# A change to a kernel

A Trainium2 kernel in raw Bass. Each change is traced through the code before it is run; then its result is given, and at the end why.

## The inputs

From the reference program:

~~~python
kernel_name = 'mk_adj_preln_d2_adj_r2_a414c7'
~~~

The reference program's inputs, by name, type and shape:

~~~text
x: float32 [32, 256, 384]
adj: float32 [32, 256, 256]
L0_gnn_W_left: float32 [2, 384, 384]
L0_gnn_W_right: float32 [2, 384, 384]
L0_gnn_W_lin: float32 [2, 384, 384]
L0_gnn_b_lin: float32 [2, 384]
L0_gnn_ln_a: float32 [2, 384]
L0_gnn_ln_b: float32 [2, 384]
L1_gnn_Wq: float32 [384, 384]
L1_gnn_Wk: float32 [384, 384]
L1_gnn_Wv: float32 [384, 384]
L1_gnn_bv: float32 [384]
L1_gnn_Wo: float32 [384, 384]
L1_gnn_bo: float32 [384]
~~~

## The kernel

This version passes the check below. Parts that the changes do not touch are left out, as marked.

~~~python
from contextlib import ExitStack
import concourse.bass as bass
from concourse import mybir
F32 = mybir.dt.float32
F32R = mybir.dt.float32r
ALU = mybir.AluOpType
ACT = mybir.ActivationFunctionType
AX = mybir.AxisListType
P = 128
GRAPHS, NODES, H = 32, 256, 384
LAYERS, HEADS = 2, 12
D = H // HEADS
KC = H // P
NB = NODES // P
HPC = P // D
PAIRS = HEADS * NB // 2
PPC = PAIRS // KC
# ... lines 18 to 21 left out
TILE = {"T": 0, "G": NB, "H": NB + KC, "U": 2 * NB + KC, "X": 3 * NB + KC}
LAYER_TILES = 4 * NB + KC
# ... lines 24 to 67 stand in the diff
        def sb(name, shape, dt=F32):
            return ctx.enter_context(nc.sbuf_tensor(name, shape, dt))
        def bank(name):
            return ctx.enter_context(nc.psum_tensor(name, [P, 512], F32))
        passed = ctx.enter_context(nc.semaphore("passed"))
        class Count:
            def __init__(self, name, per, first=0, unit=1):
                self.sem = ctx.enter_context(nc.semaphore(name))
                self.per, self.first, self.unit = per, first, unit
            def at(self, n, k):
                return n * (self.per * self.unit) + (k - self.first * self.per) * self.unit
            def due(self, n, k):
                value = self.at(n, k)
                return not isinstance(value, int) or value > 0
# ... lines 82 to 86 left out
        b_v = sb("b_v", [P, H])
        b_o = sb("b_o", [P, H])
# ... lines 89 to 95 stand in the diff
        hT_hi = sb("hT_hi", [P, KC, NODES], F32R)
        hT_lo = sb("hT_lo", [P, KC, NODES], F32R)
        g_hi = sb("g_hi", [P, KC, 2 * NODES], F32R)
        g_lo = sb("g_lo", [P, KC, 2 * NODES], F32R)
# ... lines 100 to 102 left out
        x1 = sb("x1", [P, NB, H])
# ... lines 104 to 112 left out
        adj_c = sb("adj_c", [P, NB, NODES])
        c_stats = sb("c_stats", [P, NB, 6])
# ... lines 115 to 120 stand in the diff
        qk_hi = sb("qk_hi", [P, 2, NODES], F32R)
        qk_lo = sb("qk_lo", [P, 2, NODES], F32R)
        q_stack = sb("q_stack", [P, 2, HPC, NODES], F32R)
        k_stack = sb("k_stack", [P, 2, HPC, NODES], F32R)
        v = sb("v", [P, NB, H])
        neg_t = sb("neg_t", [P, 2, 2, NODES])
        neg_max = sb("neg_max", [P, 2 * PAIRS])
        any_t = sb("any_t", [P, 2 * PAIRS])
        row_sum = sb("row_sum", [P, 2 * PAIRS])
        inv_sum = sb("inv_sum", [P, 2 * PAIRS])
# ... lines 131 to 143 stand in the diff
        pieces = [(k, c) for k in WEIGHTS for c in range(KC)]
        stages = [prob_t[:, :, :, :].rearrange("p a b c -> p (a b c)")[:, i * H:(i + 1) * H] for i in range(5)]
# ... lines 146 to 150 left out
        xres_loaded = Count("xres_loaded", 1, unit=16)
# ... lines 152 to 154 left out
        out_stored = Count("out_stored", 1, first=1, unit=16)
# ... lines 156 to 160 left out
        gnn_full = Count("gnn_full", GNN_TILES)
# ... lines 162 to 172 left out
        h_next = Count("h_next", LAYERS * NB)
        c_chain = Count("c_chain", 5, first=1)
# ... lines 175 to 182 stand in the diff
        score_free = Count("score_free", PAIRS, first=1)
        any_ready = Count("any_ready", PAIRS, first=1)
        prob_ready = Count("prob_ready", PAIRS, first=1)
        pT_full = Count("pT_full", PAIRS, first=1)
# ... lines 187 to 189 left out
        scale_spread = Count("scale_spread", KC, first=1)
# ... lines 191 to 194 left out
            return t, gnn_bank[t % GNN_BANKS]
        def gnn_before(t):
# ... lines 197 to 205 stand in the diff
            eng.wait_ge(vec_loaded.sem, 16 * 8)
        block = ctx.enter_context(nc.Block())
        @block.sync
        def _(sp):
            def load_piece(i):
                if i >= len(stages):
                    sp.wait_ge(piece_lo, i - len(stages) + 1)
                k, c = pieces[i]
                sp.dma_start(stages[i % len(stages)], w[WEIGHTS.index(k), c * P:(c + 1) * P, :])\
# ... lines 215 to 221 stand in the diff
                sp.dma_start(adj_n[:, :, :], adj[n].rearrange("(s p) j -> p s j", p=P)).then_inc(adjn_loaded.sem, 16)
                if att_ready.due(n, 0):
# ... lines 224 to 233 stand in the diff
                if score_full.due(n, (PAIRS - PAIRS, 2 * PPC - PAIRS, PPC)[c]):
                    sp.wait_ge(score_full.sem, score_full.at(n, (PAIRS - PAIRS, 2 * PPC - PAIRS, PPC)[c]))
                    sp.sem_inc(passed, 1)
                for d in range(P // D):
                    for i, (stack, part) in enumerate(((q_stack, (qk_hi, qk_lo)[d % 2]),
# ... lines 239 to 264 stand in the diff
            for i, t in enumerate([b_lin[0], b_lin[1], ln_a[0], ln_a[1], ln_b[0], ln_b[1], b_v, b_o]):
# ... lines 266 to 282 stand in the diff
        def _(pool):
            def build_masks(n):
                pool.wait_ge(adjn_loaded.sem, adjn_loaded.at(n, 1))
                pool.sem_inc(passed, 1)
                pool.wait_ge(adjt_loaded.sem, adjt_loaded.at(n, 1))
                pool.sem_inc(passed, 1)
                if gnn_free.due(n, TILE["U"] + NB + LAYER_TILES - GNN_TILES):
                    pool.wait_ge(gnn_free.sem, gnn_free.at(n, TILE["U"] + NB + LAYER_TILES - GNN_TILES))
                    pool.sem_inc(passed, 1)
                for b in range(NB):
# ... lines 293 to 297 left out
                    last = pool.affine_select(out=mask[:, b, 2 * P:3 * P], in_=adj_n[:, b, b * P:(b + 1) * P],
                                              compare_op=ALU.is_ge, fill=0.0, base=-1, pattern=[[1, P]],
                                              channel_multiplier=-1)
# ... lines 301 to 313 stand in the diff
                            pool.tensor_tensor(acc[:, s, :], x1[:, s, :], b_o[:, :], ALU.add)\
                                .then_inc(acc_ready.sem, 1)
                    elif kind == "T" and step[1] == 0:
                        build_masks(n)
                    elif kind == "E":
                        _, l, j = step
                        pool.wait_ge(u_exp.sem, u_exp.at(n, NB * l + j + 1))
                        pool.tensor_tensor(att[:, j, 0:NODES], att[:, j, 0:NODES], adj_tr[:, j, :], ALU.mult)\
                            .then_inc(att_ready.sem, 1)
                    elif kind == "X":
                        _, l, s = step
                        pool.wait_ge(z_stats.sem, z_stats.at(n, 2 * (NB * l + s) + 2))
                        pool.tensor_tensor(std[:, s:s + 1], mean_var[:, s, 1:2], power[:, 0, 0:1], ALU.pow)\
                            .then_inc(z_std.sem, 1)
                    elif kind == "LNX":
                        ln_x(n + 1)
# ... lines 330 to 335 left out
            pool.memset(ident[:, :], 0.0).then_inc(consts, 1)
            pool.wait_ge(consts, 4)
            pool.affine_select(out=ident[:, :], in_=ident[:, :], compare_op=ALU.not_equal, fill=1.0, base=0,
# ... lines 339 to 350 stand in the diff
                k, c = pieces[i]
                act.wait_ge(piece_loaded[i % len(stages)], 16 * (i // len(stages) + 1))
                act.activation(w_hi[k][:, c, :], stages[i % len(stages)], ACT.Copy).then_inc(piece_hi, 1)
            def transposed_hi(n, l, s):
                t, tile = gnn_tile("T", l, s)
# ... lines 356 to 363 stand in the diff
                    if kind == "T":
                        for s in range(NB):
                            transposed_hi(n, step[1], s)
                    elif kind == "G":
                        _, l, c = step
                        t, tile = gnn_tile("G", l, c)
                        act.wait_ge(gnn_full.sem, gnn_full.at(n, t + 1))
                        act.activation(g_hi[:, c, :], tile[:, :], ACT.Copy).then_inc(gnn_hi.sem, 1)
                    elif kind == "E":
                        _, l, j = step
                        act.wait_ge(u_masked.sem, u_masked.at(n, NB * l + j + 1))
# ... lines 375 to 390 stand in the diff
                            act.wait_ge(spread[1].sem, spread[1].at(n, SPREAD_DMAS))
# ... lines 392 to 399 stand in the diff
                        if pT_full.due(n, k - 1):
                            act.wait_ge(pT_full.sem, pT_full.at(n, k - 1))
                        for i in range(2):
                            col = 2 * k + i
                            ins = act.activation(prob[:, k % 2, i, :], neg_t[:, k % 2, i, :], ACT.Exp,
                                                 bias=neg_max[:, col:col + 1], scale=-1.0,
                                                 accum_out=row_sum[:, col:col + 1])
                        ins.then_inc(prob_ready.sem, 1)
                    elif kind == "P":
# ... lines 409 to 441 stand in the diff
                k, c = pieces[i]
# ... lines 443 to 445 left out
            def pre_norm_stats(n, src, st, mv, var, chain):
                for s in range(NB):
                    dve.bn_stats(st[:, s, :], src[:, s, :]).then_inc(chain.sem, 1)
                for s in range(NB):
                    dve.wait_ge(chain.sem, chain.at(n, s + 1))
                    dve.sem_inc(passed, 1)
# ... lines 452 to 462 left out
            def lo_relu(dst, tile, hi, cols, free):
                dve.scalar_tensor_tensor(out=dst[:, :, cols], in0=tile[:, 0:H].rearrange("p (c m) -> p c m", c=KC),
                                         scalar=0.0, in1=hi[:, :, cols].bitcast(F32),
                                         op0=ALU.max, op1=ALU.subtract).then_inc(free.sem, 1)
            def gnn_norm_stats(n, l, s):
                t, tile = gnn_tile("X", l, s)
# ... lines 469 to 480 left out
            def gnn_norm_finish(n, l, s):
                t, _ = gnn_tile("X", l, s)
# ... lines 483 to 485 left out
                dve.scalar_tensor_tensor(out=rstd[:, s:s + 1], in0=std[:, s:s + 1], scalar=(H / (H - 1.0)) ** 0.5,
                                         in1=eps_sum[:, s:s + 1], op0=ALU.mult, op1=ALU.add).then_inc(z_den.sem, 1)
# ... lines 488 to 493 left out
                if l < LAYERS - 1:
                    fin.then_inc(h_next.sem, 1)
                else:
# ... lines 497 to 507 stand in the diff
                    if kind == "CLN":
                        if h_next.due(n, 0):
                            dve.wait_ge(h_next.sem, h_next.at(n, 0))
# ... lines 511 to 518 stand in the diff
                    elif kind == "T":
                        l = step[1]
                        for s in range(NB):
                            _, tile = gnn_tile("T", l, s)
                            dve.wait_ge(gnn_hi.sem, gnn_hi.at(n, SPLITS * l + s + 1))
                            lo_relu(hT_lo, tile, hT_hi, node_cols(s), gnn_free)
                    elif kind == "G":
                        _, l, c = step
                        _, tile = gnn_tile("G", l, c)
# ... lines 528 to 530 left out
                    elif kind == "H":
                        _, l, s = step
                        t, tile = gnn_tile("H", l, s)
                        dve.wait_ge(gnn_full.sem, gnn_full.at(n, t + 1))
                        dve.tensor_tensor(h_lin[:, s, 0:H], tile[:, 0:H], b_lin[l][:, :], ALU.add)\
                            .then_inc(gnn_free.sem, 1)
                    elif kind == "U":
                        _, l, j = step
                        t, tile = gnn_tile("U", l, j)
                        i = NB * l + j
                        dve.wait_ge(gnn_full.sem, gnn_full.at(n, t + 1))
# ... lines 542 to 549 left out
                    elif kind == "XN":
                        gnn_norm_finish(n, *step[1:])
# ... lines 552 to 574 stand in the diff
                        dve.wait_ge(adjc_loaded.sem, adjc_loaded.at(n, 1))
                        dve.sem_inc(passed, 1)
                        if prob_ready.due(n, k - 1):
                            dve.wait_ge(prob_ready.sem, prob_ready.at(n, k - 1))
                            dve.sem_inc(passed, 1)
                        dve.wait_ge(score_full.sem, score_full.at(n, k + 1))
                        dve.sem_inc(passed, 1)
                        for i in range(2):
                            col = 2 * k + i
                            ins = dve.tensor_tensor_reduce(neg_t[:, k % 2, i, :],
                                                           score_bank[k % 2][:, i * NODES:(i + 1) * NODES],
# ... lines 586 to 591 stand in the diff
                    elif kind == "R":
                        c = step[1]
                        cols = slice(2 * PPC * c, 2 * PPC * (c + 1))
                        dve.wait_ge(prob_ready.sem, prob_ready.at(n, PPC * (c + 1)))
                        dve.reciprocal(inv_sum[:, cols], row_sum[:, cols]).then_inc(inv_ready.sem, 1)
                        dve.wait_ge(inv_ready.sem, inv_ready.at(n, c + 1))
                        dve.wait_ge(any_ready.sem, any_ready.at(n, PPC * (c + 1)))
                        dve.scalar_tensor_tensor(out=row_scale[:, cols], in0=any_t[:, cols], scalar=0.0,
                                                 in1=inv_sum[:, cols], op0=ALU.is_gt, op1=ALU.mult)\
# ... lines 601 to 634 stand in the diff
                terms = [(c, a, b) for c in range(chunks) for a, b in ((0, 0), (0, 1), (1, 0))]
                for i, (c, a, b) in enumerate(terms):
                    ins = pe.matmul(dst, stationary(a, c), moving(b, c), start=i == 0, stop=i == len(terms) - 1)
# ... lines 638 to 645 stand in the diff
                        for s in range(NB):
                            t, tile = gnn_tile("T", l, s)
                            if l == 0:
                                pe.wait_ge(x_normed.sem, x_normed.at(n, s + 1))
                            else:
                                pe.wait_ge(h_next.sem, h_next.at(n, NB * (l - 1) + s + 1))
# ... lines 652 to 656 left out
                            ins.then_inc(gnn_full.sem, 1)
                    elif kind == "G":
                        _, l, c = step
                        t, tile = gnn_tile("G", l, c)
                        if c == 0:
                            pe.wait_ge(gnn_free.sem, gnn_free.at(n, gnn_tile("T", l, NB - 1)[0] + 1))
# ... lines 663 to 673 left out
                        t, tile = gnn_tile("H", l, s)
# ... lines 675 to 678 left out
                    elif kind == "U":
                        _, l, j = step
                        t, tile = gnn_tile("U", l, j)
                        if j == 0:
                            pe.wait_ge(gnn_free.sem, gnn_free.at(n, gnn_tile("G", l, KC - 1)[0] + 1))
# ... lines 684 to 686 left out
                        product(tile[:, 0:3 * P], lambda a, k: hT[a][:, k, node_cols(j)],
                                lambda b, k: gT[b][:, k, first:first + 3 * P]).then_inc(gnn_full.sem, 1)
                    elif kind == "X":
                        _, l, s = step
                        t, tile = gnn_tile("X", l, s)
                        pe.wait_ge(att_ready.sem, att_ready.at(n, NB * (l + 1)))
                        pe.wait_ge(gnn_free.sem, gnn_free.at(n, gnn_tile("H", l, NB - 1)[0] + 1))
                        if gnn_free.due(n, gnn_before(t) + 1):
                            pe.wait_ge(gnn_free.sem, gnn_free.at(n, gnn_before(t) + 1))
                        for j in range(NB):
                            at = (s if j == 0 else 1 - s) * P
                            ins = pe.matmul(tile[:, 0:H + 1], att[:, j, at:at + P], h_lin[:, j, 0:H + 1],
# ... lines 699 to 733 stand in the diff
                        c, qb, pr = k // PPC, k % PPC // 2, k % 2
                        if k % PPC == 0:
# ... lines 736 to 739 left out
                        for i in range(2):
                            g = 2 * pr + i
                            ins = pe.matmul(score_bank[k % 2][:, i * NODES:(i + 1) * NODES],
                                            q_stack[:, c % 2, g, at:at + P], k_stack[:, c % 2, g, :],
                                            start=True, stop=True)
                        ins.then_inc(score_full.sem, 1)
                    elif kind == "P":
# ... lines 747 to 750 left out
                        for b in range(NB):
                            for i in range(2):
                                at = (2 * b + i) * P
                                ins = pe.transpose(pT_bank[:, at:at + P], prob[:, k % 2, i, b * P:(b + 1) * P], ident[:, :])
# ... lines 755 to 793 stand in the diff
    from concourse.bass_utils import run_bass_kernel_spmd
# ... lines 795 to 817 left out
~~~

## The check

Each version is built for the chip and then run in the instruction-level simulator with its race detector on. The run must end, and the outputs must be finite and agree with the reference within bounds. A version can fail by a data race, a semaphore race, a deadlock, NaN or inf, wrong values, a read of memory that it has not written, or a refusal by the build. The simulator fills memory that was never written with NaN and refuses most reads of bytes that still belong to an earlier tile.

## Change 1, to the kernel above

~~~diff
--- before.py
+++ after.py
@@ -24,44 +24,44 @@
 GNN_TILES = LAYERS * LAYER_TILES
 GNN_BANKS = 3
 SPLITS = NB + KC
-PROJ = {("CT", 0): 0, ("CT", 1): 1, ("QK", 0): 2, ("QK", 1): 3, ("V", 0): 4, ("V", 1): 5, ("QK", 2): 6,
-        ("O", 0): 7, ("O", 1): 8, ("O", 2): 9, ("Y", 0): 10, ("Y", 1): 11}
-PROJ_TILES = len(PROJ)
+PROJ = {("CT", 0): 0, ("CT", 1): 1, ("QK", 0): 2, ("QK", 1): 3, ("V", 0): 4, ("V", 1): 5, ("QK", 2): 6}
+OUT = {("O", 0): 0, ("O", 1): 1, ("O", 2): 2, ("Y", 0): 3, ("Y", 1): 4}
 PROJ_SPLIT = {("CT", 0): 0, ("CT", 1): 1, ("QK", 0): 2, ("QK", 1): 3, ("QK", 2): 4}
 GNN_W = ["left0", "right0", "lin0", "left1", "right1", "lin1"]
 WEIGHTS = GNN_W + ["q", "k", "v", "o"]
 FIRST_WEIGHTS = 3
 SPREAD_DMAS = 2 * P // D
-def attention_step(k):
-    return ([("S", k)] if k < PAIRS else []) + ([("P", k - 1)] if k else []) + ([("EX", k)] if k < PAIRS else [])
 ORDER = (
-    [("CLN",), ("T", 0), ("G", 0, 0), ("CNORM",), ("G", 0, 1), ("CT",), ("G", 0, 2), ("QK", 0), ("H", 0, 0),
-     ("QK", 1), ("H", 0, 1), ("U", 0, 0), ("E", 0, 0), ("U", 0, 1), ("E", 0, 1), ("V", 0)]
-    + attention_step(0) + [("V", 1)] + attention_step(1)
-    + [("X", 0, 0), ("X", 0, 1), ("XN", 0, 0), ("QK", 2), ("XN", 0, 1)]
-    + attention_step(2) + attention_step(3) + [("T", 1), ("G", 1, 0)]
-    + attention_step(4) + [("G", 1, 1), ("R", 0), ("O", 0)]
-    + attention_step(5) + [("G", 1, 2)]
-    + attention_step(6) + [("H", 1, 0)]
-    + attention_step(7) + [("H", 1, 1)]
-    + attention_step(8) + [("R", 1), ("O", 1), ("U", 1, 0), ("E", 1, 0)]
-    + attention_step(9) + [("U", 1, 1), ("E", 1, 1), ("LNX",)]
-    + attention_step(10) + attention_step(11)
-    + [("X", 1, 0), ("X", 1, 1), ("XN", 1, 0), ("XN", 1, 1)]
-    + attention_step(12) + [("R", 2), ("O", 2), ("Y", 0), ("Y", 1)]
+    ("T", 0), ("CLN",), ("last", "S", 10), ("G", 0, 0), ("last", "EX", 10), ("CNORM",), ("G", 0, 1),
+    ("last", "A", 10), ("CT", 0), ("last", "P", 10), ("CT", 1), ("last", "S", 11), ("QK", 0), ("last", "EX", 11),
+    ("G", 0, 2), ("last", "A", 11), ("last", "P", 11), ("H", 0, 0), ("last", "R", 2), ("H", 0, 1), ("last", "O", 2),
+    ("U", 0, 0), ("E", 0, 0), ("U", 0, 1), ("E", 0, 1), ("ACC",),
+    ("S", 0), ("last", "Y", 0), ("EX", 0), ("QK", 1), ("A", 0), ("P", 0),
+    ("S", 1), ("X", 0, 0), ("EX", 1), ("X", 0, 1), ("XN", 0, 0), ("XN", 0, 1), ("last", "Y", 1), ("A", 1), ("P", 1),
+    ("S", 2), ("V", 0), ("EX", 2), ("V", 1), ("A", 2), ("P", 2), ("T", 1),
+    ("S", 3), ("G", 1, 0), ("EX", 3), ("G", 1, 1), ("A", 3), ("P", 3),
+    ("S", 4), ("R", 0), ("G", 1, 2), ("EX", 4), ("O", 0), ("A", 4), ("P", 4),
+    ("S", 5), ("H", 1, 0), ("EX", 5), ("QK", 2), ("A", 5), ("P", 5),
+    ("S", 6), ("H", 1, 1), ("EX", 6), ("U", 1, 0), ("E", 1, 0), ("A", 6), ("P", 6),
+    ("S", 7), ("U", 1, 1), ("EX", 7), ("E", 1, 1), ("A", 7), ("P", 7),
+    ("S", 8), ("R", 1), ("LNX",), ("EX", 8), ("O", 1), ("X", 1, 0), ("A", 8), ("P", 8),
+    ("S", 9), ("X", 1, 1), ("EX", 9), ("XN", 1, 0), ("XN", 1, 1), ("A", 9), ("P", 9),
 )
 GNN_STEPS = {"T", "G", "H", "U", "E", "X", "XN"}
 NEXT_STEPS = {"LNX"}
-def steps_of(gnn, attention, following):
+def steps_of(n, gnn=True, attention=True, last=True, following=True):
     for s in ORDER:
-        if s[0] in GNN_STEPS:
+        if s[0] == "last":
+            if last:
+                yield n - 1, s[1:]
+        elif s[0] in GNN_STEPS:
             if gnn:
-                yield s
+                yield n, s
         elif s[0] in NEXT_STEPS:
             if following:
-                yield s
+                yield n, s
         elif attention:
-            yield s
+            yield n, s
 def build(nc, x, adj, adj_t, w, vec, out):
     ctx = ExitStack()
     with ctx:
@@ -89,7 +89,6 @@
         ident = sb("ident", [P, P])
         power = sb("power", [P, 2, NB])
         x_in = sb("x_in", [P, NB, H])
-        x_res = sb("x_res", [P, NB, H])
         adj_n = sb("adj_n", [P, NB, NODES])
         adj_tr = sb("adj_tr", [P, NB, NODES])
         mask = sb("mask", [P, NB, 3 * P])
@@ -115,6 +114,7 @@
         c_mv = sb("c_mv", [P, NB, 2])
         c_var = sb("c_var", [P, NB])
         c_rstd = sb("c_rstd", [P, NB])
+        c_norm = sb("c_norm", [P, NB, H])
         acc = sb("acc", [P, NB, H])
         cT_hi = sb("cT_hi", [P, KC, NODES], F32R)
         cT_lo = sb("cT_lo", [P, KC, NODES], F32R)
@@ -131,13 +131,12 @@
         row_scale = sb("row_scale", [P, 2 * PAIRS])
         prob = sb("prob", [P, 2, 2, NODES])
         prob_t = sb("prob_t", [P, NB, HPC, NODES])
-        c_norm = prob_t[:, 0, 0:3, :].rearrange("p a b -> p (a b)").rearrange("p (s h) -> p s h", s=NB)
         scale_t = sb("scale_t", [P, NODES])
         o_raw = sb("o_raw", [P, NODES])
         oT_hi = sb("oT_hi", [P, KC, NODES], F32R)
         oT_lo = sb("oT_lo", [P, KC, NODES], F32R)
         gnn_bank = [bank(f"gnn_bank{i}") for i in range(GNN_BANKS)]
-        proj_bank = [bank(f"proj_bank{i}") for i in range(2)]
+        proj_bank, out_bank = bank("proj_bank"), bank("out_bank")
         score_bank = [bank(f"score_bank{i}") for i in range(2)]
         pT_bank = bank("pT_bank")
         vec_loaded = Count("vec_loaded", 0)
@@ -175,8 +174,10 @@
         c_rstd_ready = Count("c_rstd_ready", 1, first=1)
         c_normed = Count("c_normed", NB, first=1)
         acc_ready = Count("acc_ready", NB, first=1)
-        proj_full = Count("proj_full", PROJ_TILES, first=1)
-        proj_free = Count("proj_free", PROJ_TILES, first=1)
+        proj_full = Count("proj_full", len(PROJ), first=1)
+        proj_free = Count("proj_free", len(PROJ), first=1)
+        out_full = Count("out_full", len(OUT), first=1)
+        out_free = Count("out_free", len(OUT), first=1)
         proj_hi = Count("proj_hi", len(PROJ_SPLIT), first=1)
         spread = [Count("spread0", 2 * SPREAD_DMAS, first=1, unit=16), Count("spread1", SPREAD_DMAS, first=1, unit=16)]
         score_full = Count("score_full", PAIRS, first=1)
@@ -197,9 +198,6 @@
             if t >= GNN_BANKS:
                 return t - GNN_BANKS
             return max(u for u in range(GNN_TILES) if u % GNN_BANKS == t) - GNN_TILES
-        def proj_tile(*key):
-            t = PROJ[key]
-            return t, proj_bank[t % 2]
         def node_cols(s):
             return slice((NB - 1 - s) * P, (NB - s) * P)
         def vec_loaded_all(eng):
@@ -215,7 +213,7 @@
                     .then_inc(piece_loaded[i % len(stages)], 16)
             def load_x(n):
                 sp.dma_start(x_in[:, :, :], x[n].rearrange("(s p) h -> p s h", p=P)).then_inc(x_loaded.sem, 16)
-            def load_graph(n):
+            def load_adj(n):
                 if mask_ready.due(n, 0):
                     sp.wait_ge(mask_ready.sem, mask_ready.at(n, 0))
                     sp.sem_inc(passed, 1)
@@ -224,10 +222,13 @@
                     sp.wait_ge(att_ready.sem, att_ready.at(n, 0))
                     sp.sem_inc(passed, 1)
                 sp.dma_start(adj_tr[:, :, :], adj_t[n].rearrange("s p j -> p s j")).then_inc(adjt_loaded.sem, 16)
-                if h_next.due(n, 0):
-                    sp.wait_ge(h_next.sem, h_next.at(n, 0))
+            def load_residual(n):
+                if acc_ready.due(n, NB):
+                    sp.wait_ge(acc_ready.sem, acc_ready.at(n, NB))
                     sp.sem_inc(passed, 1)
-                sp.dma_start(x_res[:, :, :], x[n].rearrange("(s p) h -> p s h", p=P)).then_inc(xres_loaded.sem, 16)
+                    sp.wait_ge(c_normed.sem, c_normed.at(n, NB))
+                    sp.sem_inc(passed, 1)
+                sp.dma_start(x1[:, :, :], x[n].rearrange("(s p) h -> p s h", p=P)).then_inc(xres_loaded.sem, 16)
             def stack_parts(n, c):
                 sp.wait_ge(proj_free.sem, proj_free.at(n, PROJ["QK", c] + 1))
                 sp.sem_inc(passed, 1)
@@ -239,26 +240,30 @@
                                                        (k_stack, (qk_hi, qk_lo)[d // 2]))):
                         sp.dma_start(stack[d * D:(d + 1) * D, c % 2, :, :].bitcast(F32), part[:, i, :].bitcast(F32))\
                             .then_inc(spread[c % 2].sem, 16)
-            def iteration(n, gnn, attention, following):
+            def iteration(n, gnn=True, attention=True, last=True, following=True):
+                if gnn:
+                    load_adj(n)
+                if following:
+                    sp.wait_ge(gnn_full.sem, gnn_full.at(n, NB))
+                    sp.sem_inc(passed, 1)
+                    load_x(n + 1)
                 if attention:
                     if score_free.due(n, 0):
                         sp.wait_ge(score_free.sem, score_free.at(n, 0))
                         sp.sem_inc(passed, 1)
                     sp.dma_start(adj_c[:, :, :], adj[n - 1].rearrange("(s p) j -> p s j", p=P))\
                         .then_inc(adjc_loaded.sem, 16)
+                    stack_parts(n, 0)
+                if last:
+                    sp.wait_ge(out_free.sem, out_free.at(n - 1, len(OUT)))
+                    sp.sem_inc(passed, 1)
+                    sp.dma_start(out[n - 2].rearrange("(s p) h -> p s h", p=P), acc[:, :, :])\
+                        .then_inc(out_stored.sem, 16)
                 if gnn:
-                    load_graph(n)
-                if following:
-                    sp.wait_ge(gnn_full.sem, gnn_full.at(n, NB))
-                    sp.sem_inc(passed, 1)
-                    load_x(n + 1)
+                    load_residual(n)
                 if attention:
-                    for c in range(KC):
-                        stack_parts(n, c)
-                    sp.wait_ge(proj_free.sem, proj_free.at(n, PROJ_TILES))
-                    sp.sem_inc(passed, 1)
-                    sp.dma_start(out[n - 1].rearrange("(s p) h -> p s h", p=P), acc[:, :, :])\
-                        .then_inc(out_stored.sem, 16)
+                    stack_parts(n, 1)
+                    stack_parts(n, 2)
             load_x(0)
             for i in range(len(stages)):
                 load_piece(i)
@@ -266,17 +271,19 @@
                 sp.dma_start(t[:, :], vec[i:i + 1, :].to_broadcast([P, H])).then_inc(vec_loaded.sem, 16)
             for i in range(len(stages), FIRST_WEIGHTS * KC):
                 load_piece(i)
-            load_graph(0)
+            load_adj(0)
+            load_residual(0)
             for i in range(FIRST_WEIGHTS * KC, len(pieces)):
                 load_piece(i)
             sp.wait_ge(gnn_full.sem, gnn_full.at(0, NB))
             sp.sem_inc(passed, 1)
             load_x(1)
-            iteration(1, True, True, True)
+            iteration(1, last=False)
             with sp.Fori(2, GRAPHS - 1) as n:
-                iteration(n, True, True, True)
-            iteration(GRAPHS - 1, True, True, False)
-            iteration(GRAPHS, False, True, False)
+                iteration(n)
+            iteration(GRAPHS - 1, following=False)
+            iteration(GRAPHS, gnn=False, following=False)
+            iteration(GRAPHS + 1, gnn=False, attention=False, following=False)
             sp.wait_ge(out_stored.sem, out_stored.at(GRAPHS, 1))
             sp.sem_inc(passed, 1)
         @block.gpsimd
@@ -301,13 +308,14 @@
                     if b < NB - 1:
                         last.then_inc(mask_part.sem, 1)
                 last.then_inc(mask_ready.sem, 1)
-            def iteration(n, gnn, attention, following):
-                for step in steps_of(gnn, attention, following):
+            def iteration(n, **graphs):
+                for n, step in steps_of(n, **graphs):
                     kind = step[0]
                     if kind == "CLN":
                         pool.wait_ge(c_chain.sem, c_chain.at(n, 5))
                         pool.tensor_tensor(c_rstd[:, :], c_var[:, :], power[:, 1, :], ALU.pow)\
                             .then_inc(c_rstd_ready.sem, 1)
+                    elif kind == "ACC":
                         if out_stored.due(n, 0):
                             pool.wait_ge(out_stored.sem, out_stored.at(n, 0))
                         for s in range(NB):
@@ -339,12 +347,13 @@
                                pattern=[[-1, P]], channel_multiplier=1).then_inc(consts, 1)
             vec_loaded_all(pool)
             ln_x(0)
-            iteration(0, True, False, True)
-            iteration(1, True, True, True)
+            iteration(0, attention=False, last=False)
+            iteration(1, last=False)
             with pool.Fori(2, GRAPHS - 1) as n:
-                iteration(n, True, True, True)
-            iteration(GRAPHS - 1, True, True, False)
-            iteration(GRAPHS, False, True, False)
+                iteration(n)
+            iteration(GRAPHS - 1, following=False)
+            iteration(GRAPHS, gnn=False, following=False)
+            iteration(GRAPHS + 1, gnn=False, attention=False, following=False)
         @block.scalar
         def _(act):
             def split_piece(i):
@@ -356,8 +365,8 @@
                 act.wait_ge(gnn_full.sem, gnn_full.at(n, t + 1))
                 act.activation(hT_hi[:, :, node_cols(s)], tile[:, 0:H].rearrange("p (c m) -> p c m", c=KC), ACT.Relu)\
                     .then_inc(gnn_hi.sem, 1)
-            def iteration(n, gnn, attention, following):
-                for step in steps_of(gnn, attention, following):
+            def iteration(n, **graphs):
+                for n, step in steps_of(n, **graphs):
                     if later_pieces:
                         split_piece(later_pieces.pop(0))
                     kind = step[0]
@@ -375,16 +384,14 @@
                         act.activation(att[:, j, 0:NODES], att[:, j, 0:NODES], ACT.Exp, scale=float(H) ** -0.5)\
                             .then_inc(u_exp.sem, 1)
                     elif kind == "CT":
-                        for s in range(NB):
-                            t, tile = proj_tile("CT", s)
-                            act.wait_ge(proj_full.sem, proj_full.at(n, t + 1))
-                            act.activation(cT_hi[:, :, s * P:(s + 1) * P],
-                                           tile[:, 0:H].rearrange("p (c m) -> p c m", c=KC), ACT.Relu)\
-                                .then_inc(proj_hi.sem, 1)
+                        s = step[1]
+                        act.wait_ge(proj_full.sem, proj_full.at(n, PROJ[step] + 1))
+                        act.activation(cT_hi[:, :, s * P:(s + 1) * P],
+                                       proj_bank[:, 0:H].rearrange("p (c m) -> p c m", c=KC), ACT.Relu)\
+                            .then_inc(proj_hi.sem, 1)
                     elif kind == "QK":
                         c = step[1]
-                        t, tile = proj_tile("QK", c)
-                        act.wait_ge(proj_full.sem, proj_full.at(n, t + 1))
+                        act.wait_ge(proj_full.sem, proj_full.at(n, PROJ[step] + 1))
                         if c == 1:
                             act.wait_ge(spread[0].sem, spread[0].at(n, SPREAD_DMAS))
                         elif c == 2:
@@ -392,8 +399,8 @@
                         else:
                             if spread[0].due(n, 0):
                                 act.wait_ge(spread[0].sem, spread[0].at(n, 0))
-                        act.activation(qk_hi[:, 0, :], tile[:, 0:NODES], ACT.Copy, scale=0.5 * float(H) ** -0.5)
-                        act.activation(qk_hi[:, 1, :], tile[:, NODES:2 * NODES], ACT.Copy).then_inc(proj_hi.sem, 1)
+                        act.activation(qk_hi[:, 0, :], proj_bank[:, 0:NODES], ACT.Copy, scale=0.5 * float(H) ** -0.5)
+                        act.activation(qk_hi[:, 1, :], proj_bank[:, NODES:2 * NODES], ACT.Copy).then_inc(proj_hi.sem, 1)
                     elif kind == "EX":
                         k = step[1]
                         act.wait_ge(score_free.sem, score_free.at(n, k + 1))
@@ -409,33 +416,28 @@
                         k = step[1]
                         c, qb, pr = k // PPC, k % PPC // 2, k % 2
                         act.wait_ge(pT_full.sem, pT_full.at(n, k + 1))
-                        if k % PPC == 0:
-                            if c:
-                                act.wait_ge(proj_full.sem, proj_full.at(n, PROJ["O", c - 1] + 1))
-                            else:
-                                act.wait_ge(proj_full.sem, proj_full.at(n, PROJ["CT", 1] + 1))
+                        if k % PPC == 0 and out_full.due(n, OUT["O", (c - 1) % KC] + 1 - (0 if c else len(OUT))):
+                            act.wait_ge(out_full.sem, out_full.at(n, OUT["O", (c - 1) % KC] + 1 - (0 if c else len(OUT))))
                         act.activation(prob_t[:, :, 2 * pr:2 * pr + 2, qb * P:(qb + 1) * P],
                                        pT_bank[:, :].rearrange("p (a b m) -> p a b m", a=NB, b=2), ACT.Copy)\
                             .then_inc(pT_free.sem, 1)
                     elif kind == "O":
-                        c = step[1]
-                        t, tile = proj_tile("O", c)
-                        act.wait_ge(proj_full.sem, proj_full.at(n, t + 1))
-                        if c:
-                            act.wait_ge(proj_free.sem, proj_free.at(n, PROJ["O", c - 1] + 1))
-                        else:
-                            if proj_free.due(n, PROJ["O", KC - 1] + 1 - PROJ_TILES):
-                                act.wait_ge(proj_free.sem, proj_free.at(n, PROJ["O", KC - 1] + 1 - PROJ_TILES))
-                        act.activation(scale_t[:, :], tile[:, NODES:2 * NODES], ACT.Copy).then_inc(scale_spread.sem, 1)
+                        act.wait_ge(out_full.sem, out_full.at(n, OUT[step] + 1))
+                        before = OUT[step] if step[1] else OUT["O", KC - 1] + 1 - len(OUT)
+                        if out_free.due(n, before):
+                            act.wait_ge(out_free.sem, out_free.at(n, before))
+                        act.activation(scale_t[:, :], out_bank[:, NODES:2 * NODES], ACT.Copy)\
+                            .then_inc(scale_spread.sem, 1)
             later_pieces = list(range(FIRST_WEIGHTS * KC, len(pieces)))
             for i in range(FIRST_WEIGHTS * KC):
                 split_piece(i)
-            iteration(0, True, False, True)
-            iteration(1, True, True, True)
+            iteration(0, attention=False, last=False)
+            iteration(1, last=False)
             with act.Fori(2, GRAPHS - 1) as n:
-                iteration(n, True, True, True)
-            iteration(GRAPHS - 1, True, True, False)
-            iteration(GRAPHS, False, True, False)
+                iteration(n)
+            iteration(GRAPHS - 1, following=False)
+            iteration(GRAPHS, gnn=False, following=False)
+            iteration(GRAPHS + 1, gnn=False, attention=False, following=False)
         @block.vector
         def _(dve):
             def split_piece(i):
@@ -497,11 +499,10 @@
                     fin.then_inc(z_part.sem, 1)
                     dve.wait_ge(z_part.sem, z_part.at(n, s + 1))
                     dve.wait_ge(xres_loaded.sem, xres_loaded.at(n, 1))
-                    dve.wait_ge(acc_ready.sem, acc_ready.at(n, NB))
-                    dve.scalar_tensor_tensor(out=x1[:, s, :], in0=z[:, s, :], scalar=0.0, in1=x_res[:, s, :],
+                    dve.scalar_tensor_tensor(out=x1[:, s, :], in0=z[:, s, :], scalar=0.0, in1=x1[:, s, :],
                                              op0=ALU.max, op1=ALU.add).then_inc(h_next.sem, 1)
-            def iteration(n, gnn, attention, following):
-                for step in steps_of(gnn, attention, following):
+            def iteration(n, **graphs):
+                for n, step in steps_of(n, **graphs):
                     if later_pieces:
                         split_piece(later_pieces.pop(0))
                     kind = step[0]
@@ -511,8 +512,6 @@
                         pre_norm_stats(n, x1, c_stats, c_mv, c_var, c_chain)
                     elif kind == "CNORM":
                         dve.wait_ge(c_rstd_ready.sem, c_rstd_ready.at(n, 1))
-                        if proj_full.due(n, PROJ["O", KC - 1] + 1 - PROJ_TILES):
-                            dve.wait_ge(proj_full.sem, proj_full.at(n, PROJ["O", KC - 1] + 1 - PROJ_TILES))
                         for s in range(NB):
                             dve.tensor_scalar(c_norm[:, s, :], x1[:, s, :], c_mv[:, s, 0:1], c_rstd[:, s:s + 1],
                                               ALU.subtract, ALU.mult).then_inc(c_normed.sem, 1)
@@ -552,23 +551,19 @@
                     elif kind == "LNX":
                         ln_x(n + 1)
                     elif kind == "CT":
-                        for s in range(NB):
-                            _, tile = proj_tile("CT", s)
-                            dve.wait_ge(proj_hi.sem, proj_hi.at(n, s + 1))
-                            lo_relu(cT_lo, tile, cT_hi, slice(s * P, (s + 1) * P), proj_free)
+                        s = step[1]
+                        dve.wait_ge(proj_hi.sem, proj_hi.at(n, PROJ_SPLIT[step] + 1))
+                        lo_relu(cT_lo, proj_bank, cT_hi, slice(s * P, (s + 1) * P), proj_free)
                     elif kind == "QK":
-                        c = step[1]
-                        _, tile = proj_tile("QK", c)
-                        dve.wait_ge(proj_hi.sem, proj_hi.at(n, PROJ_SPLIT["QK", c] + 1))
-                        dve.scalar_tensor_tensor(out=qk_lo[:, 0, :], in0=tile[:, 0:NODES], scalar=0.5 * float(H) ** -0.5,
+                        dve.wait_ge(proj_hi.sem, proj_hi.at(n, PROJ_SPLIT[step] + 1))
+                        dve.scalar_tensor_tensor(out=qk_lo[:, 0, :], in0=proj_bank[:, 0:NODES], scalar=0.5 * float(H) ** -0.5,
                                                  in1=qk_hi[:, 0, :].bitcast(F32), op0=ALU.mult, op1=ALU.subtract)
-                        dve.tensor_tensor(qk_lo[:, 1, :], tile[:, NODES:2 * NODES], qk_hi[:, 1, :].bitcast(F32),
+                        dve.tensor_tensor(qk_lo[:, 1, :], proj_bank[:, NODES:2 * NODES], qk_hi[:, 1, :].bitcast(F32),
                                           ALU.subtract).then_inc(proj_free.sem, 1)
                     elif kind == "V":
                         s = step[1]
-                        t, tile = proj_tile("V", s)
-                        dve.wait_ge(proj_full.sem, proj_full.at(n, t + 1))
-                        dve.tensor_tensor(v[:, s, :], tile[:, 0:H], b_v[:, :], ALU.add).then_inc(proj_free.sem, 1)
+                        dve.wait_ge(proj_full.sem, proj_full.at(n, PROJ[step] + 1))
+                        dve.tensor_tensor(v[:, s, :], proj_bank[:, 0:H], b_v[:, :], ALU.add).then_inc(proj_free.sem, 1)
                     elif kind == "S":
                         k = step[1]
                         qb = k % PPC // 2
@@ -586,6 +581,8 @@
                                                            adj_c[:, qb, :], -2.0, BIG, ALU.add, ALU.min,
                                                            neg_max[:, col:col + 1])
                         ins.then_inc(score_free.sem, 1)
+                    elif kind == "A":
+                        k = step[1]
                         dve.wait_ge(score_free.sem, score_free.at(n, k + 1))
                         dve.tensor_reduce(any_t[:, 2 * k:2 * k + 2], neg_t[:, k % 2, :, :], AX.X, ALU.max,
                                           apply_absolute_value=True).then_inc(any_ready.sem, 1)
@@ -601,34 +598,33 @@
                             .then_inc(scale_ready.sem, 1)
                     elif kind == "O":
                         c = step[1]
-                        _, tile = proj_tile("O", c)
                         dve.wait_ge(scale_spread.sem, scale_spread.at(n, c + 1))
-                        dve.tensor_tensor(o_raw[:, :], tile[:, 0:NODES], scale_t[:, :], ALU.mult)\
-                            .then_inc(proj_free.sem, 1)
-                        dve.wait_ge(proj_free.sem, proj_free.at(n, PROJ["O", c] + 1))
+                        dve.tensor_tensor(o_raw[:, :], out_bank[:, 0:NODES], scale_t[:, :], ALU.mult)\
+                            .then_inc(out_free.sem, 1)
+                        dve.wait_ge(out_free.sem, out_free.at(n, OUT[step] + 1))
                         dve.tensor_copy(oT_hi[:, c, :], o_raw[:, :]).then_inc(o_part.sem, 1)
                         dve.wait_ge(o_part.sem, o_part.at(n, c + 1))
                         dve.tensor_tensor(oT_lo[:, c, :], o_raw[:, :], oT_hi[:, c, :].bitcast(F32), ALU.subtract)\
                             .then_inc(o_split.sem, 1)
                     elif kind == "Y":
                         s = step[1]
-                        t, tile = proj_tile("Y", s)
-                        dve.wait_ge(proj_full.sem, proj_full.at(n, t + 1))
+                        dve.wait_ge(out_full.sem, out_full.at(n, OUT[step] + 1))
                         dve.wait_ge(acc_ready.sem, acc_ready.at(n, NB))
-                        dve.tensor_tensor(acc[:, s, :], tile[:, 0:H], acc[:, s, :], ALU.add)\
-                            .then_inc(proj_free.sem, 1)
+                        dve.tensor_tensor(acc[:, s, :], out_bank[:, 0:H], acc[:, s, :], ALU.add)\
+                            .then_inc(out_free.sem, 1)
             dve.wait_ge(consts, 5)
             ln_x(0)
             later_pieces = list(range(FIRST_WEIGHTS * KC, len(pieces)))
             for i in range(FIRST_WEIGHTS * KC):
                 split_piece(i)
             vec_loaded_all(dve)
-            iteration(0, True, False, True)
-            iteration(1, True, True, True)
+            iteration(0, attention=False, last=False)
+            iteration(1, last=False)
             with dve.Fori(2, GRAPHS - 1) as n:
-                iteration(n, True, True, True)
-            iteration(GRAPHS - 1, True, True, False)
-            iteration(GRAPHS, False, True, False)
+                iteration(n)
+            iteration(GRAPHS - 1, following=False)
+            iteration(GRAPHS, gnn=False, following=False)
+            iteration(GRAPHS + 1, gnn=False, attention=False, following=False)
         @block.tensor
         def _(pe):
             def product(dst, stationary, moving, chunks=KC):
@@ -638,8 +634,8 @@
                 return ins
             hT, cT, gT, oT = (hT_hi, hT_lo), (cT_hi, cT_lo), (g_hi, g_lo), (oT_hi, oT_lo)
             wt = (w_hi, w_lo)
-            def iteration(n, gnn, attention, following):
-                for step in steps_of(gnn, attention, following):
+            def iteration(n, **graphs):
+                for n, step in steps_of(n, **graphs):
                     kind = step[0]
                     if kind == "T":
                         l = step[1]
@@ -699,35 +695,32 @@
                                             start=j == 0, stop=j == NB - 1)
                         ins.then_inc(gnn_full.sem, 1)
                     elif kind == "CT":
-                        for s in range(NB):
-                            t, tile = proj_tile("CT", s)
-                            pe.wait_ge(c_normed.sem, c_normed.at(n, s + 1))
-                            if proj_free.due(n, t - 1):
-                                pe.wait_ge(proj_free.sem, proj_free.at(n, t - 1))
-                            for c in range(KC):
-                                ins = pe.transpose(tile[:, c * P:(c + 1) * P], c_norm[:, s, c * P:(c + 1) * P],
-                                                   ident[:, :])
-                            ins.then_inc(proj_full.sem, 1)
+                        s = step[1]
+                        pe.wait_ge(c_normed.sem, c_normed.at(n, s + 1))
+                        if proj_free.due(n, PROJ[step]):
+                            pe.wait_ge(proj_free.sem, proj_free.at(n, PROJ[step]))
+                        for c in range(KC):
+                            ins = pe.transpose(proj_bank[:, c * P:(c + 1) * P], c_norm[:, s, c * P:(c + 1) * P],
+                                               ident[:, :])
+                        ins.then_inc(proj_full.sem, 1)
                     elif kind == "QK":
                         c = step[1]
-                        t, tile = proj_tile("QK", c)
-                        if proj_free.due(n, t - 1):
-                            pe.wait_ge(proj_free.sem, proj_free.at(n, t - 1))
+                        if proj_free.due(n, PROJ[step]):
+                            pe.wait_ge(proj_free.sem, proj_free.at(n, PROJ[step]))
                         if c == 0:
                             pe.wait_ge(proj_free.sem, proj_free.at(n, PROJ["CT", NB - 1] + 1))
                             if isinstance(n, int) and n == 1:
                                 pe.wait_ge(piece_lo, len(pieces))
                         for i, key in enumerate(("q", "k")):
-                            ins = product(tile[:, i * NODES:(i + 1) * NODES],
+                            ins = product(proj_bank[:, i * NODES:(i + 1) * NODES],
                                           lambda a, k: wt[a][key][:, k, c * P:(c + 1) * P],
                                           lambda b, k: cT[b][:, k, :])
                         ins.then_inc(proj_full.sem, 1)
                     elif kind == "V":
                         s = step[1]
-                        t, tile = proj_tile("V", s)
-                        if proj_free.due(n, t - 1):
-                            pe.wait_ge(proj_free.sem, proj_free.at(n, t - 1))
-                        product(tile[:, 0:H], lambda a, k: cT[a][:, k, s * P:(s + 1) * P],
+                        if proj_free.due(n, PROJ[step]):
+                            pe.wait_ge(proj_free.sem, proj_free.at(n, PROJ[step]))
+                        product(proj_bank[:, 0:H], lambda a, k: cT[a][:, k, s * P:(s + 1) * P],
                                 lambda b, k: wt[b]["v"][:, k, :]).then_inc(proj_full.sem, 1)
                     elif kind == "S":
                         k = step[1]
@@ -755,39 +748,38 @@
                         ins.then_inc(pT_full.sem, 1)
                     elif kind == "O":
                         c = step[1]
-                        t, tile = proj_tile("O", c)
                         pe.wait_ge(scale_ready.sem, scale_ready.at(n, c + 1))
                         pe.wait_ge(pT_free.sem, pT_free.at(n, PPC * (c + 1)))
                         pe.wait_ge(proj_free.sem, proj_free.at(n, PROJ["V", NB - 1] + 1))
-                        if proj_free.due(n, t - 1):
-                            pe.wait_ge(proj_free.sem, proj_free.at(n, t - 1))
+                        if out_free.due(n, OUT[step]):
+                            pe.wait_ge(out_free.sem, out_free.at(n, OUT[step]))
                         for b in range(NB):
                             for g in range(HPC):
                                 head = HPC * c + g
-                                pe.matmul(tile[g * D:(g + 1) * D, 0:NODES], v[:, b, head * D:(head + 1) * D],
+                                pe.matmul(out_bank[g * D:(g + 1) * D, 0:NODES], v[:, b, head * D:(head + 1) * D],
                                           prob_t[:, b, g, :], start=b == 0, stop=b == NB - 1)
                         for qb in range(NB):
                             for g in range(HPC):
                                 col = 2 * PPC * c + HPC * qb + g
-                                ins = pe.matmul(tile[g * D:(g + 1) * D, NODES + qb * P:NODES + (qb + 1) * P],
+                                ins = pe.matmul(out_bank[g * D:(g + 1) * D, NODES + qb * P:NODES + (qb + 1) * P],
                                                 row_scale[:, col:col + 1].to_broadcast([P, D]), ident[:, :],
                                                 start=True, stop=True)
-                        ins.then_inc(proj_full.sem, 1)
+                        ins.then_inc(out_full.sem, 1)
                     elif kind == "Y":
                         s = step[1]
-                        t, tile = proj_tile("Y", s)
                         pe.wait_ge(o_split.sem, o_split.at(n, KC))
-                        if proj_free.due(n, t - 1):
-                            pe.wait_ge(proj_free.sem, proj_free.at(n, t - 1))
-                        product(tile[:, 0:H], lambda a, k: oT[a][:, k, s * P:(s + 1) * P],
-                                lambda b, k: wt[b]["o"][:, k, :]).then_inc(proj_full.sem, 1)
+                        if out_free.due(n, OUT[step]):
+                            pe.wait_ge(out_free.sem, out_free.at(n, OUT[step]))
+                        product(out_bank[:, 0:H], lambda a, k: oT[a][:, k, s * P:(s + 1) * P],
+                                lambda b, k: wt[b]["o"][:, k, :]).then_inc(out_full.sem, 1)
             pe.wait_ge(consts, 5)
-            iteration(0, True, False, True)
-            iteration(1, True, True, True)
+            iteration(0, attention=False, last=False)
+            iteration(1, last=False)
             with pe.Fori(2, GRAPHS - 1) as n:
-                iteration(n, True, True, True)
-            iteration(GRAPHS - 1, True, True, False)
-            iteration(GRAPHS, False, True, False)
+                iteration(n)
+            iteration(GRAPHS - 1, following=False)
+            iteration(GRAPHS, gnn=False, following=False)
+            iteration(GRAPHS + 1, gnn=False, attention=False, following=False)
 def kernel(**inputs):
     import numpy as np
     import concourse.bacc as bacc
~~~

### Trace

1. Hunks in order.
   - Constants: `PROJ` keeps 7 tiles, new `OUT` has 5, `attention_step` goes, `ORDER` is rewritten with `("last", ...)`, and `steps_of` yields graph and step.
   - Buffers: `x_res` removed, `c_norm` becomes its own [P, 2, 384], and the two `proj_bank`s become `proj_bank` and `out_bank`.
   - Semaphores: `proj_full/free` have per=7; new `out_full/out_free` have per=5.
   - SP: `load_adj`, `load_residual` (DMA into `x1`), `iteration` reordered, the store moved one iteration later, one more trailing iteration.
   - Pool: `ACC` split out of `CLN`, later in the order.
   - ACT: CT/QK/P/O retargeted to the new banks and counts.
   - DVE: the residual is added in place from `x1`, the `acc_ready` wait before it goes, the `CNORM` wait on `proj_full` goes, and `A` is split from `S`.
   - PE: CT, QK, V use `proj_bank`; O, Y use `out_bank`.

2. Space and banks. `x_res` and `c_norm` are both 2*384*4 = 3072 bytes per partition, so SBUF is neutral. PSUM holds 3 gnn + 1 proj + 1 out + 2 score + 1 pT = 8 banks, the eight banks per partition that the Trainium skill gives. It fits.

3. Tile order. `ORDER` runs CT0, CT1, QK0, QK1, V0, V1, QK2, matching `PROJ` 0..6. For OUT, one body runs O2, Y0, Y1 of n-1, then O0, O1 of n; across bodies this is 0,1,2,3,4. PE waits `proj_free.at(n, PROJ[step])`, which is every earlier tile, so the single bank is drained before each reuse. The counts agree.

4. Does removal of the `CNORM` wait or of the CT wait in ACT's `P` expose `prob_t`? `c_norm` no longer lies in `prob_t`. At n=1, `out_full.at(1, 2+1-5)` = 5-2-5 = -2, so no wait is issued. The weight stages in `prob_t` are done by then: PE waits `piece_lo, len(pieces)` before QK0 at n=1, and P waits `pT_full` from PE later. For c = 0 at later n, P waits for O2 of n-1, the last reader of that `prob_t`. Closed by those two waits.

5. Does the residual DMA clobber `x1`? The readers of the finished `x1` are CLN and CNORM on DVE and ACC on Pool. `load_residual` waits `acc_ready.at(n, NB)` and `c_normed.at(n, NB)`. At n=0 both are skipped, since at(0,2) = 0; nothing has used `x1` yet. XN of layer 1 waits `xres_loaded.at(n, 1)` = 16(n+1), which counts loads 0..n. Reading and writing `x1` elementwise in one VectorE operation at identical addresses is the same pattern for input and output. Ordered.

6. Does splitting `A` from `S` let `neg_t` be overwritten? S(k+2) rewrites slot k%2 after `prob_ready.at(n, k+1)`, which covers EX(k), and after A(k+1)'s wait on `score_free.at(n, k+2)`, which S(k+1), issued after A(k) on the same DVE queue, raises. That holds across the wrap too: last A 10 and A 11 precede S0 and S1.

7. Score stacks: `stack_parts(n, 0)` waits for `score_full.at(n, 0)` = 12(n-1), met by last S 11 in body n. S0 of n follows it in `ORDER`, so that dependency runs forward.

8. Next the store and `ACC`. SP: `if last:` waits `out_free.at(n - 1, len(OUT))` and then stores `out[n - 2]`. Pool: `out_stored.due(n, 0)` leads to `pool.wait_ge(out_stored.sem, out_stored.at(n, 0))`, with per=1, first=1, unit=16, so the value is 16(n-1).
   - n=1: value 0, no wait; `iteration(1, last=False)` has no store.
   - n=2, first loop trip: value 16. The first store ever issued is the one in SP's iteration(2), that of `out[0]`.
   - n=17: value 256, and stores from iterations 2..17 number 16. Again the store of the same iteration is needed.
   - n=32: value 496, 31 stores through iteration 32.
   The final `out_stored.at(32, 1)` = 512 matches 32 stores in iterations 2..33.

9. Can that store happen while Pool stands at ACC? For n=2 SP needs `out_free` at 5 + 5 - 5 = 5. Its increments come from DVE: O0 and O1 in body 1, then last O2, last Y0 and last Y1 in body 2. The fifth is last Y 1. DVE must therefore reach `("last", "Y", 1)` in body 2 with Pool stopped at ACC.

10. DVE's order in body 2 after ACC's place is: S0, last Y 0, QK1, A0, S1, X 0 0, X 0 1, XN 0 0, XN 0 1, then last Y 1. Last Y 0 gets through on `acc_ready.at(1, 2)` = 2, made in body 1. XN calls `gnn_norm_finish`, which reads `in0=std[:, s:s + 1]`. The writer of `std` is Pool: `pool.tensor_tensor(std[:, s:s + 1], mean_var[:, s, 1:2], power[:, 0, 0:1], ALU.pow)` with `.then_inc(z_std.sem, 1)`, in Pool's X step.

11. Where is Pool's X step? `ORDER` has `("E", 0, 1), ("ACC",), ("S", 0), ...` and then `("X", 0, 0)`. The Pool loop walks `steps_of` in that order, so X 0 0 of graph 2 comes after ACC. A wait placed on Pool ahead of X's instruction holds it back; the Trainium skill describes each engine as one instruction stream with its own sequencer.

12. Does DVE really wait for `z_std` before reading `std`? Lines 483 to 485, directly before the read, are left out. `z_std` is incremented only for that read, and `std` is a single buffer refilled for every graph and layer by another engine; without a wait the starting kernel would have an unordered Pool write and DVE read there, yet it passes its race detector. A wait by DVE on Pool's X follows from that.

13. The cycle at n=2: Pool at ACC needs store 1; SP's store needs `out_free` 5; that needs DVE's last Y 1; DVE stands earlier at XN 0 0 for Pool's `z_std`; Pool gives that only after ACC. Could some other increment release it? `out_stored` is raised only by SP's store, `out_free` only by DVE's O and Y, `z_std` only by Pool's X. Nothing breaks it. In the passing code the acc addition stood in CLN, and its store belonged to the preceding iteration, so no such loop existed.

14. Could another fault precede it? Bodies 0 and 1 run with `last=False`; ACC does not wait there, and steps 2 to 7 found their accesses ordered. Engine legality holds: PE alone writes the new banks, ACT and DVE read them, and Pool touches only SBUF.

15. Weighing: the cycle is reached on every schedule in the first loop trip, with semaphore values fixed by program order. No earlier race or refusal was found. The forecast is that the run stops with Pool, SP and DVE waiting on one another.

Verdict before the run: it deadlocks (chance of passing: 4 in 100).

### Result

The version deadlocked.

~~~text
DeadlockException: Deadlock detected!
simulate(): machine quiescent with 25 timeline(s) still parked — deadlock:
  core 0 I-1950: parked on SemWait { wait: SyncWait { sync_type: semaphore, id: 128, ant_name: Some("z_std"), wait_mode: sem_ge_reg, wait_value: None, wait_reg: Some("DVE_tmp_1947") }, receive_overhead_ns: 11 }
  core 0 I-231: parked on SemWait { wait: SyncWait { sync_type: semaphore, id: 141, ant_name: Some("out_free"), wait_mode: sem_ge_reg, wait_value: None, wait_reg: Some("SP_tmp_228") }, receive_overhead_ns: 0 }
  core 0 I-3825: parked on SemWait { wait: SyncWait { sync_type: semaphore, id: 139, ant_name: Some("proj_free"), wait_mode: sem_ge_reg, wait_value: None, wait_reg: Some("PE_tmp_3822") }, receive_overhead_ns: 29 }
  core 0 I-499: parked on SemWait { wait: SyncWait { sync_type: semaphore, id: 115, ant_name: Some("out_stored"), wait_mode: sem_ge_reg, wait_value: None, wait_reg: Some("Pool_tmp_496") }, receive_overhead_ns: 35 }
[cut]
~~~

## Trying a fix

Step 13 found this cycle: I-499 is Pool on `out_stored`, I-231 SP on `out_free`, I-1950 DVE on `z_std`; I-3825, PE on `proj_free`, likely follows at `V`. The list is cut. `ACC` must follow both `X` steps and last `Y` 1, keeping its store wait.

~~~diff
--- before.py
+++ after.py
@@ -36,7 +36,7 @@
     ("last", "A", 10), ("CT", 0), ("last", "P", 10), ("CT", 1), ("last", "S", 11), ("QK", 0), ("last", "EX", 11),
     ("G", 0, 2), ("last", "A", 11), ("last", "P", 11), ("H", 0, 0), ("last", "R", 2), ("H", 0, 1), ("last", "O", 2),
-    ("U", 0, 0), ("E", 0, 0), ("U", 0, 1), ("E", 0, 1), ("ACC",),
+    ("U", 0, 0), ("E", 0, 0), ("U", 0, 1), ("E", 0, 1),
     ("S", 0), ("last", "Y", 0), ("EX", 0), ("QK", 1), ("A", 0), ("P", 0),
-    ("S", 1), ("X", 0, 0), ("EX", 1), ("X", 0, 1), ("XN", 0, 0), ("XN", 0, 1), ("last", "Y", 1), ("A", 1), ("P", 1),
+    ("S", 1), ("X", 0, 0), ("EX", 1), ("X", 0, 1), ("XN", 0, 0), ("XN", 0, 1), ("last", "Y", 1), ("ACC",), ("A", 1), ("P", 1),
     ("S", 2), ("V", 0), ("EX", 2), ("V", 1), ("A", 2), ("P", 2), ("T", 1),
     ("S", 3), ("G", 1, 0), ("EX", 3), ("G", 1, 1), ("A", 3), ("P", 3),
~~~

Pool now issues both `X` powers before it waits for the store, so DVE reaches last `Y` 1 and SP can store. No count or buffer changes. The new risk is that `load_residual` and `stack_parts(n, 1)` follow a later `ACC`; neither is needed before `QK` 2 or `S` 4, and `ACC` needs nothing that late. A race hidden behind the first stop is the remaining doubt, so a pass is likely. Chance of passing: 85 in 100.

The patched version passed the check.

The run confirms that moving `("ACC",)` ends the deadlock; the patched version was not run on a chip. The patch cures the fault and keeps the later store, giving up only the earlier place of `ACC` in Pool's order. "`ACC` must follow both `X` steps and last `Y` 1" says too much: Pool has no `Y` step, so a place after `("X", 0, 1)` satisfies the cycle's order too.

## Why change 1 failed

The deciding rule comes from the code: Pool's stream is in order, so a count it waits for may not depend on a signal that it gives only later. Before the change the store was issued in the preceding body, ahead of the wait on it. A chip would hang too, since the Trainium skill's page on debugging hangs names unsatisfiable semaphore waits as a cause.

The trace in hindsight. The forecast was right. Steps 8 to 13 decided it, with step 11 placing Pool's X behind ACC. The counts 16, 256, 496, 512 and `out_free` 5 recount correctly.

Step 12 rested on left-out lines for DVE's wait on `z_std`; the parked wait in the message settles that such a wait exists. The race closures of steps 4 to 6 are consistent with the pass of the patched version, which differs only in the place of ACC. The trace named no second fault, and the run showed none.

To carry over. When a store is moved into a later software-pipelined iteration, recount the wait that guards the buffer's next fill, and check that no step the store depends on sits behind that wait in the waiting engine's own program order.
